# A change to a kernel

A Trainium2 kernel in raw Bass. Each change is traced through the code before it is run; then its result is given, and at the end why.

## The inputs

From the reference program:

~~~python
kernel_name = 'mk_adaln_ffn_d2_seqx_r8_3f1e5d'
~~~

The reference program's inputs, by name, type and shape:

~~~text
x: float32 [64, 32, 512]
itok_B_78_3631: int32 [64]
itok_B_2_6: int32 [64]
L0_cond_log_dt: float32 [32]
L0_cond_C: float32 [32, 64, 2]
L0_cond_log_A_real: float32 [32, 64]
L0_cond_A_imag: float32 [32, 64]
L0_cond_D: float32 [32]
L0_ffn_w1: float32 [1792, 512]
L0_ffn_w1_scale: float32 [14, 4]
L0_ffn_w3: float32 [1792, 512]
L0_ffn_w3_scale: float32 [14, 4]
L0_ffn_w2: float32 [512, 1792]
L0_ffn_w2_scale: float32 [4, 14]
L1_cond_W_gate: float32 [1376, 512]
L1_cond_W_up: float32 [1376, 512]
L1_cond_W_down: float32 [512, 1376]
L1_cond_A_gate: float32 [1, 16, 16, 512]
L1_cond_B_gate: float32 [1, 16, 1376, 16]
L1_cond_A_up: float32 [1, 16, 16, 512]
L1_cond_B_up: float32 [1, 16, 1376, 16]
L1_cond_A_down: float32 [1, 16, 16, 1376]
L1_cond_B_down: float32 [1, 16, 512, 16]
L1_ffn_W: float32 [512, 512]
L1_ffn_b: float32 [512]
~~~

## The kernel

This version passes the check below. Parts that the changes do not touch are left out, as marked.

~~~python
from contextlib import ExitStack
import numpy as np
import concourse.bass as bass
from concourse import mybir
F32 = mybir.dt.float32
F32R = mybir.dt.float32r
BF16 = mybir.dt.bfloat16
I32 = mybir.dt.int32
ALU = mybir.AluOpType
ACT = mybir.ActivationFunctionType
AX = mybir.AxisListType
P = 128
BATCH, HEADS, L = 64, 32, 512
TOK = BATCH * HEADS
KB = L // P
NT = 4
TT = TOK // NT
HPT = HEADS // NT
BPT = BATCH // NT
F0, F1 = 1792, 1376
NF0 = F0 // P
NF1 = -(-F1 // P)
NC0 = NF0 // 2
NC1 = -(-NF1 // 2)
EXP, RANK = 16, 16
GB = P // RANK
NG = BATCH // GB
NSUB = TOK // P
GT = GB * HEADS
NSTATE = 64
NA, NB = 16, 32
KROW = L + P
YD = 3
MAGIC = float(3 << 22)
LN2_HI, LN2_LO = 0.693359375, -2.12194440e-4
LOG2E = 1.4426950408889634
TWO_PI = 6.283185
EPS = 1e-5
def bc(ap, dim, n):
    ap = ap.unsqueeze(dim)
    shape = list(ap.shape)
    shape[dim] = n
    return ap.to_broadcast(shape)
def build(nc, x_t, par, d_row, length, idx, w0, sc0, w1, tab_a, tab_l, tab_bd, wq, bias, rowbase, out):
    with ExitStack() as top:
        scope = [top]
        def sb(name, shape, dt=F32):
            return scope[0].enter_context(nc.sbuf_tensor(name, shape, dt))
        def sem(name):
            return top.enter_context(nc.semaphore(name))
        krev = nc.dram_tensor("krev", (HEADS, KROW), F32, kind="Internal").ap()
        ps_gu = [top.enter_context(nc.psum_tensor(f"ps_gu{i}", [P, 512], F32))[:] for i in range(3)]
        ps_d = top.enter_context(nc.psum_tensor("ps_d", [P, 4, 512], F32))
        ps_t = top.enter_context(nc.psum_tensor("ps_t", [P, 512], F32))
        G_BANK, U_BANK = (0, 2), (1, 0)
        acc = sb("acc", [P, KB, TOK])
        a_hi = sb("a_hi", [P, KB, TOK], F32R)
# ... lines 58 to 62 left out
            dn_f = sb("dn_f", [P, 4, L])
# ... lines 64 to 66 left out
        raw = sb("raw", [P, 2, 3, L])
# ... lines 68 to 71 left out
        ident_f = sb("ident_f", [P, P])
# ... lines 73 to 84 left out
        def by_head(t):
            return t[:].rearrange("p k (b h) -> p k b h", h=HEADS)
        def past(eng, s, n):
            if not (isinstance(n, int) and n == 0):
                eng.wait_ge(s, n)
        def mm3(pe, out_ap, st_hi, st_lo, mv_hi, mv_lo, start, stop, skip=False):
            pe.matmul(out_ap, st_hi, mv_hi, start=start, stop=False, skip_group_check=skip)
            pe.matmul(out_ap, st_hi, mv_lo, start=False, stop=False, skip_group_check=skip)
            return pe.matmul(out_ap, st_lo, mv_hi, start=False, stop=stop, skip_group_check=skip)
# ... lines 94 to 106 left out
        s_ev, s_evk, s_x1h, s_x1l = sem("s_ev"), sem("s_evk"), sem("s_x1h"), sem("s_x1l")
# ... lines 108 to 115 left out
        e_b, e_cc, e_qm, e_wp, e_wm, e_wq, e_ss, e_am, e_rt, e_cl, e_qb, e_tp, e_qt = (sem(n) for n in (
            "e_b", "e_cc", "e_qm", "e_wp", "e_wm", "e_wq", "e_ss", "e_am", "e_rt", "e_cl", "e_qb", "e_tp", "e_qt"))
        e_w = [sem(f"e_w{i}") for i in range(2)]
        e_zf, e_xs, e_xt, e_y, e_yb, e_gb, e_op, e_od, e_out = (sem(n) for n in (
            "e_zf", "e_xs", "e_xt", "e_y", "e_yb", "e_gb", "e_op", "e_od", "e_out"))
        ss, am, ra, cc, dq = (sb(n, [P, NSUB]) for n in ("ss", "am", "ra", "cc", "dq"))
        with ExitStack() as layer0:
# ... lines 123 to 148 left out
            S = sb("S", [P, HEADS, NA])
# ... lines 150 to 173 left out
        zf = z_new[:, :, 0:2 * TT]
        qb = z_new[:].bitcast(BF16)[:, :, 4 * TT:6 * TT]
# ... lines 176 to 183 left out
        ad_lo = sb("ad_lo", [P, 2, 2 * P], F32R)
        b_lo = sb("b_lo", [P, 2, 2, 2 * P], F32R)
        with ExitStack() as last_stage:
            scope[0] = last_stage
            gb = sb("gb", [P, YD, L])
        scope[0] = top
        td = sb("td", [P, TOK])
        CL = NC0 + NC1 - 1
        M1, ML = NC0 * NT, CL * NT
        RL = ML - M1
        tdm = s_act[:, 1]
        bd_raw = raw[:, 1, 0:2]
        bd_hi = gu_hi[:, 1].rearrange("p a k n -> p a (k n)")
        bd_lo = gu_lo[:, 1].rearrange("p a k n -> p a (k n)")
        bias_sb = raw[:, 1, 2]
        x_sum = [dn_f[:, 1], dn_f[:, 3]]
        w_q = raw[:, 0, 0:2].rearrange("p a n -> p (a n)").bitcast(BF16).rearrange("p (k n) -> p k n", n=L)
        w_blk = [raw[:, i, 2] for i in range(2)]
        ps_y = [ps_gu[1], ps_gu[0]]
        q_bank = [ps_gu[2].bitcast(BF16), ps_t[:].bitcast(BF16)]
        o_rows = out.rearrange("b h n -> (b h) n")
        def x_tile(a, t, k):
            return a[:, k, :, t * HPT:(t + 1) * HPT]
        def lanes(t):
            return t[:, 0:2].rearrange("p a n -> p (a n)")
        def b_rows(f):
            return lr_raw[:, :, f * 2 * P:(f + 1) * 2 * P]
        def gather(pool, dst, table, group):
            return pool.indirect_dma_start(out=dst, out_offset=None, in_=table,
                                           in_offset=bass.IndirectOffsetOnAxis(ap=group, axis=0))
        with nc.Block() as block:
            @block.sync
            def _(sp):
# ... lines 217 to 221 left out
                for f in range(2):
                    sp.dma_start(raw[:, f].rearrange("p a n -> p (a n)"), w0[f]).then_inc(s_raw0[f], 16)
                sp.dma_start(acc[:], x_t).then_inc(s_x, 16)
                sp.dma_start(rowb[:], rowbase).then_inc(s_rb, 16)
# ... lines 226 to 241 left out
                def weights(c):
                    for f in range(2):
                        sp.wait_ge(s_wlg[f], c)
                        sp.wait_ge(s_wld[f], c)
                        sp.dma_start(raw[:, f].rearrange("p a n -> p (a n)"),
                                     w0[bass.ds(c * 2 + f, 1)].rearrange("a p n -> p (a n)")).then_inc(s_raw0[f], 16)
# ... lines 248 to 256 left out
                for f in range(2):
                    sp.wait_ge(s_wlg[f], NC0)
                    sp.wait_ge(s_wld[f], NC0)
                    sp.dma_start(raw[:, f].rearrange("p a n -> p (a n)"), w1[f]).then_inc(s_raw0[f], 16)
                with sp.Fori(NC0, CL) as c:
                    for f in range(2):
# ... lines 263 to 269 left out
                for k in range(KB):
                    if k >= 2:
                        sp.wait_ge(e_wq, k - 1)
                    sp.dma_start(w_blk[k % 2], wq[:, k]).then_inc(e_w[k % 2], 16)
                sp.wait_ge(e_wq, KB)
                sp.dma_start(bias_sb, bass.AP(tensor=bias.tensor, offset=0, ap=[[0, P], [1, L]])).then_inc(e_b, 16)
                for s in range(NSUB):
                    if s % 4 == 3:
# ... lines 278 to 283 left out
            def _(pool):
# ... lines 285 to 298 left out
                def link(ins):
                    pool_chain[0] += 1
                    ins.then_inc(s_plink, 1)
                    pool.wait_ge(s_plink, pool_chain[0])
                def ts(o, i, a, b, op0, op1=None):
                    link(pool.tensor_scalar(o, i, a, b, op0, op1) if op1 is not None
                         else pool.tensor_scalar(o, i, a, 0.0, op0, ALU.add))
                def tt(o, i, j, op):
                    link(pool.tensor_tensor(o, i, j, op))
                def stt(o, i, s, j, op0, op1):
                    ts(t2, i, s, None, op0)
                    tt(o, t2, j, op1)
                def poly_expm1(p, r):
                    ts(p, r, 1.0 / 5040, None, ALU.mult)
                    for c in (1.0 / 720, 1.0 / 120, 1.0 / 24, 1.0 / 6, 0.5, 1.0):
                        stt(p, p, c, r, ALU.add, ALU.mult)
# ... lines 315 to 363 left out
                pool.affine_select(out=lm, in_=lm, compare_op=ALU.is_ge, fill=0.0, base=RANK - 1,
                                   pattern=[[RANK, GB], [0, HEADS]], channel_multiplier=-1).then_inc(s_grid, 1)
                pool.memset(ident_f[:], 0.0).then_inc(s_id, 1)
                pool.wait_ge(s_id, 1)
                pool.affine_select(out=ident_f[:], in_=ident_f[:], compare_op=ALU.not_equal, fill=1.0, base=0,
# ... lines 369 to 386 left out
                def step(t):
                    for g in range(2):
                        gather(pool, lr_raw[:, g], tab_l, rows[:, 2 * t + g:2 * t + g + 1]).then_inc(r_l, 16)
                def lora_down_rows(t):
                    for g in range(2):
                        gather(pool, bd_raw[:, g], tab_bd, rows0[:, 2 * t + g:2 * t + g + 1]).then_inc(r_bd, 16)
# ... lines 393 to 403 left out
                        pool.sem_inc(r_turn, 1)
                        step(t)
                    pool.wait_ge(r_l, c * (32 * NT) + 32 * (NT - M1))
                    pool.sem_inc(r_turn, 1)
                    pool.tensor_scalar(rows[:], rows[:], float(EXP * RANK), 0.0, ALU.add, ALU.add).then_inc(r_next, 1)
                    pool.wait_ge(r_next, c + (1 - NC0))
                    pool.wait_ge(r_bl, c * NT + (NT - M1))
                    pool.wait_ge(r_lt, c * NT + (NT - M1))
                    pool.sem_inc(r_turn, 1)
                    step(0)
                pool.wait_ge(s_wlg[1], CL + 1)
                pool.wait_ge(s_wld[1], CL + 1)
                lora_down_rows(0)
                def x_sums(first, end):
                    for s in range(first, end):
                        if s >= 2:
                            pool.wait_ge(e_xt, s - 1)
                        sl = slice(s * P, (s + 1) * P)
                        pool.tensor_tensor(x_sum[s % 2].rearrange("p (k n) -> p k n", k=KB), a_hi[:, :, sl].bitcast(F32),
                                           a_lo[:, :, sl].bitcast(F32), ALU.add).then_inc(e_xs, 1)
                for t in range(1, NT):
                    pool.wait_ge(r_bl, RL + t)
                    pool.wait_ge(r_lt, RL + t)
                    step(t)
                    if t == 2:
                        pool.wait_ge(s_d[1], ML)
                    if t >= 2:
                        x_sums(4 * t - 8, 4 * t - 4)
                    pool.wait_ge(r_bdl, t)
                    lora_down_rows(t)
                x_sums(8, NSUB)
                for s in range(NSUB):
                    if s % 4 == 3:
                        continue
                    pool.wait_ge(e_gb, s + 1)
                    pool.wait_ge(s_ev, ML + s // 4 + 1)
                    pool.tensor_tensor(z[:, s], z[:, s], gb[:, s % YD], ALU.add).then_inc(e_op, 1)
            @block.tensor
            def _(pe):
                pe.wait_ge(s_sf, 4)
                pe.wait_ge(s_grid, 2)
                for t in range(NT):
                    pe.matmul(pk[:, t], onehot[:], dm[:, t * HPT:(t + 1) * HPT, :], start=True, stop=True)
                    for h in range(HPT):
                        last = pe.matmul(pk[:, t, h, :], S[:, t * HPT + h, :], Fm[:, t * HPT + h, :], start=False, stop=True,
                                         skip_group_check=True)
                    last.then_inc(s_kp, 1)
                pe.wait_ge(s_x, 16)
                pe.wait_ge(s_id, 2)
                def conv(t):
                    if t:
                        pe.wait_ge(s_T, 16 * (t + 1))
                    for q in range(4):
# ... lines 457 to 464 left out
                        for i in range(2):
                            hh = 2 * q + i
                            for d in range(KB):
                                last = pe.matmul(bank[:, i, d:KB, :], toep[:, hh, L - P * (d + 1):L - P * d],
                                                 acc4[:, 0:KB - d, :, t * HPT + hh], start=(d == 0), stop=True,
                                                 skip_group_check=True)
                        last.then_inc(s_conv, 1)
                def chunk(c, first, last_chunk):
                    for t in range(NT):
# ... lines 474 to 476 left out
                        for f in range(2):
# ... lines 478 to 481 left out
                            for k in range(KB):
                                mv = (a_hi4[:, k, :, t * HPT:(t + 1) * HPT], a_lo4[:, k, :, t * HPT:(t + 1) * HPT])
                                last = mm3(pe, ps_gu[G_BANK[f]], gu_hi[:, f, 0, k], gu_lo[:, f, 0, k], *mv,
                                           start=(k == 0), stop=(k == KB - 1))
                            last.then_inc(s_g[f], 1)
                            if f:
                                pe.wait_ge(s_silu[0], m + 1)
                            elif not (first and t == 0):
                                pe.wait_ge(s_mul[0], m)
                            for k in range(KB):
                                mv = (a_hi4[:, k, :, t * HPT:(t + 1) * HPT], a_lo4[:, k, :, t * HPT:(t + 1) * HPT])
                                last = mm3(pe, ps_gu[U_BANK[f]], gu_hi[:, f, 1, k], gu_lo[:, f, 1, k], *mv,
                                           start=(k == 0), stop=(k == KB - 1))
                            last.then_inc(s_u[f], 1)
                        if first and t + 1 < NT:
                            conv(t + 1)
# ... lines 498 to 512 left out
                def transposes(u, n):
                    pe.wait_ge(c_a[u], n * 16 + 16)
                    past(pe, c_al[u], n)
                    for j in range(2 * KB):
                        last = pe.transpose(a_bank[u][:, j * P:(j + 1) * P], ar_raw[:, u, j * P:(j + 1) * P], ident_f[:])
                    last.then_inc(c_tr[u], 1)
                def pair(i, last_pair):
                    for u in range(2):
# ... lines 521 to 528 left out
                        for w in range(2):
                            for k in range(KB):
                                if first and u == 0 and w == 0:
                                    pe.wait_ge(s_x1l, KB * (NT - 1) + k + 1)
                                last = mm3(pe, t_bank[u][:, w], ar_hi[:, u, w * KB + k], ar_lo[:, u, w * KB + k],
                                           a_hi[:, k, at], a_lo[:, k, at], start=(k == 0), stop=(k == KB - 1), skip=True)
                        last.then_inc(c_tp[u], 1)
                pe.wait_ge(s_ev, M1)
                transposes(0, 0)
                pair(0, False)
# ... lines 539 to 541 left out
                def gate_up(bank, w, f, slot, t, b_ready):
                    at = slice(t * TT, (t + 1) * TT)
                    for k in range(KB):
                        mm3(pe, bank, gu_hi[:, f, w, k], gu_lo[:, f, w, k], a_hi[:, k, at], a_lo[:, k, at],
                            start=(k == 0), stop=(k == KB - 1))
                    pe.wait_ge(r_bl, b_ready)
                    for g in range(2):
                        at = slice((2 * t + g) * GT, (2 * t + g + 1) * GT)
                        wn = slice(w * P, (w + 1) * P)
                        last = mm3(pe, bank[:, g * GT:(g + 1) * GT], b_hi[:, slot, g, wn], b_lo[:, slot, g, wn],
                                   t_hi[:, w, at], t_lo[:, w, at], start=False, stop=True, skip=True)
                    return last
                def transposes(bank, nf, r):
                    pe.wait_ge(r_l, r * 32 + 32)
                    for f in range(nf):
                        for g in range(2):
                            last = pe.transpose(bank[:, (2 * f + g) * P:(2 * f + g + 1) * P],
                                                lr_raw[:, g, (4 + f) * P:(5 + f) * P], ident_f[:])
                    last.then_inc(r_lt, 1)
                def down(nf, c, t, m):
                    for f in range(nf):
                        if t == 0:
                            pe.wait_ge(s_wld[f], c + 1)
                        pe.wait_ge(s_hl[f], m + 1)
                        if f == 0:
                            pe.wait_ge(s_ev, m)
                        for s in range(4):
                            sl = slice(s * P, (s + 1) * P)
                            last = mm3(pe, ps_d[:, s], h_hi[:, f, sl], h_lo[:, f, sl], dn_hi[:, f], dn_lo[:, f],
                                       start=(f == 0), stop=(f == nf - 1 and nf == 2), skip=True)
                    last.then_inc(s_d[1], 1)
                def lora_hidden(slots, m):
                    for f, slot in enumerate(slots):
                        pe.wait_ge(s_hl[f], m + 1)
                        for g in range(2):
                            sl = slice(g * P, (g + 1) * P)
                            last = mm3(pe, ps_t[:, g * GT:(g + 1) * GT], ad_hi[:, slot, sl], ad_lo[:, slot, sl],
                                       h_hi[:, f, g * GT:(g + 1) * GT], h_lo[:, f, g * GT:(g + 1) * GT],
                                       start=(f == 0 and g == 0), stop=(f == len(slots) - 1), skip=True)
                    last.then_inc(q_td, 1)
                pe.sem_inc(q_td, 1)
                with pe.Fori(NC0, CL) as c:
# ... lines 584 to 593 left out
                            else:
                                pe.wait_ge(s_mul[0], m)
                            gate_up(ps_gu[U_BANK[f]], 1, f, f, t, r + 1).then_inc(s_u[f], 1)
                            if f == 0:
                                pe.wait_ge(q_tev, r + 1)
                                transposes(ps_t, 2, r)
                        down(2, c, t, m)
                        pe.wait_ge(r_adl, r + 1)
                        lora_hidden((0, 1), m)
                def x_rows(t):
                    pe.wait_ge(e_zf, t + 1)
                    for s in range(4):
                        pe.wait_ge(e_xs, 4 * t + s + 1)
                        for k in range(KB):
                            sl = slice(k * P, (k + 1) * P)
                            last = pe.transpose(ps_d[:, s, sl], x_sum[s % 2][:, sl], ident_f[:])
                        last.then_inc(e_xt, 1)
                def quantised(t):
                    pe.wait_ge(r_adl, RL + min(t + 3, NT))
                    pe.wait_ge(q_tev, RL + (t + 3, t + 3, NT + 1, NT + 1)[t])
                    for j in range(2):
                        if t:
                            pe.wait_ge(e_qt, 2 * t - 1 + j)
                        pe.wait_ge(e_qb, 4 * t + 2 * j + 2)
                        for n in range(2 * KB):
                            last = pe.transpose(q_bank[j][:, n * P:(n + 1) * P], qb[:, j, n * P:(n + 1) * P], ident_b[:])
                        last.then_inc(e_tp, 1)
                def ahead(t):
                    m = ML + t
                    if t == 0:
                        pe.wait_ge(s_wlg[0], CL + 1)
# ... lines 625 to 644 left out
                def products(first, end):
                    for s in range(first, end):
                        t = s // 4
                        pe.wait_ge(e_qt, s // 2 + 1)
                        if s >= 2:
                            pe.wait_ge(e_yb, s - 1)
                        for k in range(KB):
                            at = (s % 2) * L + k * P
                            last = pe.matmul(ps_y[s % 2], q_t[:, (s % 4) // 2, t, at:at + P], w_q[:, k],
                                             start=(k == 0), stop=(k == KB - 1))
                        last.then_inc(e_y, 1)
                ahead(0)
                for t in range(NT):
# ... lines 658 to 668 left out
                    if t == NT - 1:
                        pe.wait_ge(e_wq, KB)
                        pe.wait_ge(s_mul[0], ML + NT)
                        pe.wait_ge(s_silu[0], ML + NT)
                        products(0, 2)
                    down(1, CL, t, m)
                    pe.wait_ge(r_tdl, t + 1)
                    pe.wait_ge(r_bdl, t + 1)
                    for s in range(4):
                        sl = slice(s * P, (s + 1) * P)
                        last = mm3(pe, ps_d[:, s], h_hi[:, 1, sl], h_lo[:, 1, sl], bd_hi[:, s // 2], bd_lo[:, s // 2],
                                   start=False, stop=True, skip=True)
                    last.then_inc(q_bd, 1)
                products(2, 3)
                quantised(2)
# ... lines 684 to 688 left out
            def _(act):
# ... lines 690 to 702 left out
                def conv_high(t):
                    for q in range(4):
                        h0 = t * HPT + 2 * q
                        act.wait_ge(s_cmul, 4 * t + q + 1)
                        act.activation(a_hi4[:, :, :, h0:h0 + 2].rearrange("p k b h -> p h k b"),
                                       ytmp[:, q % 2].rearrange("p h (k b) -> p h k b", k=KB), ACT.Copy).then_inc(s_yhi, 1)
# ... lines 709 to 746 left out
                def split(u, n):
                    act.wait_ge(c_tr[u], n + 1)
                    past(act, c_tp[u], n)
                    act.activation(ar_hi[:, u].rearrange("p k n -> p (k n)"), a_bank[u], ACT.Copy).then_inc(c_ah[u], 1)
                def pair(i, last_pair):
                    for u in range(2):
                        if not (last_pair and u):
                            split(1 - u, i + u)
                        act.wait_ge(c_tm[u], i + 1)
                        act.activation(t_hi[:, :, bass.ds(i * (2 * GT) + u * GT, GT)],
                                       tm[:, u].rearrange("p (a n) -> p a n", a=2), ACT.Copy).then_inc(c_th[u], 1)
                split(0, 0)
                pair(0, False)
# ... lines 760 to 762 left out
                def gate(f, m):
                    act.wait_ge(s_g[f], m + 1)
                    act.wait_ge(s_hl[f], m)
                    act.activation(s_act[:, f], ps_gu[G_BANK[f]], ACT.Silu).then_inc(s_silu[f], 1)
                def hidden_high(f, m, r):
                    act.wait_ge(s_mul[f], m + 1)
                    act.wait_ge(s_d[1], m)
                    act.wait_ge(q_td, r + 1)
                    act.activation(h_hi[:, f], s_act[:, f], ACT.Copy).then_inc(s_hh[f], 1)
                def down_rows(bank, slots, r):
                    act.wait_ge(r_lt, r + 1)
                    n = 2 * P * len(slots)
                    act.activation(ad_hi[:, slots[0]:slots[-1] + 1].rearrange("p f n -> p (f n)"), bank[:, 0:n],
                                   ACT.Copy).then_inc(r_adh, 1)
                def b_split(r):
                    act.wait_ge(r_l, r * 32 + 32)
                    for f in range(2):
                        act.activation(b_hi[:, f], b_rows(f), ACT.Copy).then_inc(r_bh, 1)
                act.wait_ge(c_tp[0], NG // 2)
                b_split(0)
                with act.Fori(NC0, CL) as c:
                    for t in range(NT):
# ... lines 785 to 787 left out
                        for f in range(2):
# ... lines 789 to 793 left out
                            if last_tile:
                                act.wait_ge(s_raw0[f], c * 16 + 32)
                                act.wait_ge(s_u[f], m + 1)
                                act.activation(gu_hi[:, f].rearrange("p a k n -> p (a k n)"), lanes(raw[:, f]),
                                               ACT.Copy).then_inc(s_whg[f], 1)
                        act.wait_ge(s_u[1], m + 1)
                        b_split(r + 1)
                        if last_tile:
                            act.wait_ge(s_d[1], m + 1)
                            for f in range(2):
                                act.activation(dn_hi[:, f], raw[:, f, 2], ACT.Copy).then_inc(s_whd[f], 1)
                def b_split_last(t):
                    act.wait_ge(r_l, (RL + t) * 32 + 32)
                    if t >= 2:
                        act.wait_ge(s_u[0], ML + t - 1)
                    act.activation(b_hi[:, t % 2], b_rows(0), ACT.Copy).then_inc(r_bh, 1)
                def bd_split(t):
                    act.wait_ge(r_bd, (t + 1) * 32)
                    act.wait_ge(s_u[1], ML)
                    if t:
                        act.wait_ge(q_bd, t)
                    act.activation(bd_hi, bd_raw, ACT.Copy).then_inc(r_bdh, 1)
                def statistics(t):
                    act.wait_ge(e_zf, t + 1)
                    for i in range(4):
                        s = 4 * t + i
                        if s >= 2:
                            act.wait_ge(e_ss, s - 1)
                        act.activation(junk[:, s % 2], zf[:, i // 2, (i % 2) * L:(i % 2 + 1) * L], ACT.Square,
                                       accum_out=ss[:, s:s + 1]).then_inc(e_ss, 1)
                    act.wait_ge(e_ss, 4 * t + 4)
                    act.activation(ra[:, 4 * t:4 * t + 4], ss[:, 4 * t:4 * t + 4], ACT.Sqrt, scale=1.0 / L,
                                   bias=epsb[:]).then_inc(e_rt, 1)
                def to_bf16(t, subs):
                    for i in subs:
                        v = zf[:, i // 2, (i % 2) * L:(i % 2 + 1) * L]
                        if i == subs[0]:
                            act.wait_ge(e_cc, t + 1)
                            for n in subs:
                                vn = zf[:, n // 2, (n % 2) * L:(n % 2 + 1) * L]
                                act.activation(vn, vn, ACT.Copy, scale=cc[:, 4 * t + n:4 * t + n + 1], bias=MAGIC).then_inc(e_qm, 1)
                        act.wait_ge(e_cl, 4 * t + i + 1)
                        if t == 0:
                            act.wait_ge(s_u[0], ML + 3)
                        else:
                            act.wait_ge(e_tp, 2 * t)
                        at = slice((i % 2) * L, (i % 2 + 1) * L)
                        act.activation(qb[:, i // 2, at], v, ACT.Copy, bias=-MAGIC).then_inc(e_qb, 1)
                def keep_quantised(t):
                    for j in range(2):
                        act.wait_ge(e_tp, 2 * t + j + 1)
                        act.activation(q_t[:, j, t], q_bank[j], ACT.Copy).then_inc(e_qt, 1)
                def start(t):
                    gate(0, ML + t)
                    act.wait_ge(q_td, RL + t if t >= 2 else RL + 1)
                    down_rows(ps_gu[2], (t % 2,), RL + t)
                start(0)
                hidden_high(0, ML, RL)
                b_split_last(1)
                bd_split(0)
                start(1)
                for t in range(NT):
                    act.wait_ge(r_tdm, t + 1)
                    if t:
                        act.wait_ge(q_bd, t)
                    act.activation(h_hi[:, 1], tdm, ACT.Copy).then_inc(r_tdh, 1)
                    if t + 1 < NT:
                        hidden_high(0, ML + t + 1, RL + t + 1)
                    if t + 2 < NT:
                        b_split_last(t + 2)
                    if t:
                        to_bf16(t - 1, (2, 3))
                    if t + 1 < NT:
                        bd_split(t + 1)
                    if t >= 2:
                        keep_quantised(t - 1)
                    statistics(t)
                    if t == 1:
                        keep_quantised(0)
                    if t + 2 < NT:
                        start(t + 2)
                    if t + 1 < NT:
                        to_bf16(t, (0, 1))
                def gelu(first, end):
                    for s in range(first, end):
                        act.wait_ge(e_yb, s + 1)
                        if s >= YD:
                            v = s - YD
                            if v % 4 == 3:
                                act.wait_ge(e_od, v // 4 + 1)
                            else:
                                act.wait_ge(e_op, v - v // 4 + 1)
                        act.activation(gb[:, s % YD], yb[:, s % YD], ACT.Gelu).then_inc(e_gb, 1)
                gelu(0, YD)
                to_bf16(3, (0, 1, 2, 3))
                keep_quantised(3)
                gelu(YD, NSUB)
            @block.vector
            def _(dve):
                def link(ins):
                    chain[0] += 1
                    ins.then_inc(s_chain, 1)
                    dve.wait_ge(s_chain, chain[0])
                def ts(o, i, a, b, op0, op1=None):
                    link(dve.tensor_scalar(o, i, a, b, op0, op1) if op1 is not None
                         else dve.tensor_scalar(o, i, a, None, op0))
                def tt(o, i, j, op):
                    link(dve.tensor_tensor(o, i, j, op))
                def stt(o, i, s, j, op0, op1):
                    link(dve.scalar_tensor_tensor(out=o, in0=i, scalar=s, in1=j, op0=op0, op1=op1))
                def poly_expm1(p, r):
                    ts(p, r, 1.0 / 5040, None, ALU.mult)
                    for c in (1.0 / 720, 1.0 / 120, 1.0 / 24, 1.0 / 6, 0.5, 1.0):
                        stt(p, p, c, r, ALU.add, ALU.mult)
                def exp32(o, i, n):
                    xc, k, r, p = (t[:, 0:n] for t in tmp)
                    ki = kint[:, 0:n]
                    ts(xc, i, -87.0, 88.0, ALU.max, ALU.min)
                    ts(k, xc, LOG2E, MAGIC, ALU.mult, ALU.add)
                    ts(k, k, MAGIC, None, ALU.subtract)
                    stt(r, k, -LN2_HI, xc, ALU.mult, ALU.add)
                    stt(r, k, -LN2_LO, r, ALU.mult, ALU.add)
                    poly_expm1(p, r)
                    ts(ki, k, 127.0, float(1 << 23), ALU.add, ALU.mult)
                    stt(o, p, 1.0, ki.bitcast(F32), ALU.add, ALU.mult)
# ... lines 919 to 973 left out
                def low_half(t, q):
                    j = 4 * t + q
                    h0 = t * HPT + 2 * q
                    dve.wait_ge(s_yhi, j + 1)
                    hv = a_hi4[:, :, :, h0:h0 + 2].rearrange("p k b h -> p h k b").bitcast(F32)
                    dve.tensor_tensor(a_lo4[:, :, :, h0:h0 + 2].rearrange("p k b h -> p h k b"),
                                      ytmp[:, q % 2].rearrange("p h (k b) -> p h k b", k=KB), hv, ALU.subtract).then_inc(s_ylo, 1)
                def masked(t):
                    for q in range(4):
                        dve.wait_ge(s_conv, 4 * t + q + 1)
                        if 4 * t + q >= 2:
                            dve.wait_ge(s_yhi, 4 * t + q - 1)
                            dve.wait_ge(s_ylo, 4 * t + q - 1)
                        dve.tensor_tensor(ytmp[:, q % 2], conv_bank[q % 2].rearrange("p (i n) -> p i n", i=2),
                                          bc(cmask[:].rearrange("p k b -> p (k b)"), 1, 2), ALU.mult).then_inc(s_cmul, 1)
                        if q:
                            low_half(t, q - 1)
                    low_half(t, 3)
# ... lines 992 to 1044 left out
                def split(u, n):
                    dve.wait_ge(c_ah[u], n + 1)
                    dve.tensor_tensor(ar_lo[:, u].rearrange("p k n -> p (k n)"), a_bank[u],
                                      ar_hi[:, u].rearrange("p k n -> p (k n)").bitcast(F32), ALU.subtract).then_inc(c_al[u], 1)
                def pair(i, last_pair):
                    for u in range(2):
                        if not (last_pair and u):
                            split(1 - u, i + u)
                        dve.wait_ge(c_tp[u], i + 1)
                        past(dve, c_tl[u], i)
                        dve.tensor_tensor(tm[:, u].rearrange("p (a n) -> p a n", a=2), t_bank[u],
                                          bc(lmask[:], 1, 2), ALU.mult).then_inc(c_tm[u], 1)
                        dve.wait_ge(c_th[u], i + 1)
                        at = bass.ds(i * (2 * GT) + u * GT, GT)
                        dve.tensor_tensor(t_lo[:, :, at], tm[:, u].rearrange("p (a n) -> p a n", a=2),
                                          t_hi[:, :, at].bitcast(F32), ALU.subtract).then_inc(c_tl[u], 1)
# ... lines 1061 to 1065 left out
                def link(ins):
                    chain[0] += 1
                    ins.then_inc(s_chain, 1)
                    dve.wait_ge(s_chain, chain[0])
                def up(f, m):
                    dve.wait_ge(s_u[f], m + 1)
                    dve.wait_ge(s_silu[f], m + 1)
                    dve.tensor_tensor(s_act[:, f], s_act[:, f], ps_gu[U_BANK[f]], ALU.mult).then_inc(s_mul[f], 1)
                def hidden_low(f, m):
                    dve.wait_ge(s_hh[f], m + 1)
                    dve.tensor_tensor(h_lo[:, f], s_act[:, f], h_hi[:, f].bitcast(F32), ALU.subtract).then_inc(s_hl[f], 1)
                def down_rows(bank, slots, r):
                    dve.wait_ge(r_adh, r + 1)
                    n = 2 * P * len(slots)
                    sl = slice(slots[0], slots[-1] + 1)
                    dve.tensor_tensor(ad_lo[:, sl].rearrange("p f n -> p (f n)"), bank[:, 0:n],
                                      ad_hi[:, sl].rearrange("p f n -> p (f n)").bitcast(F32), ALU.subtract).then_inc(r_adl, 1)
                def td_add(t, r):
                    dve.wait_ge(q_td, r + 2)
                    ts = td[:, t * TT:(t + 1) * TT]
                    dve.tensor_tensor(ts, ts, ps_t[:], ALU.add).then_inc(q_tev, 1)
                def b_split(n):
                    for f in range(2):
                        dve.wait_ge(r_bh, n + f + 1)
                        ins = dve.tensor_tensor(b_lo[:, f], b_rows(f), b_hi[:, f].bitcast(F32), ALU.subtract)
                        ins.then_inc(r_bl, 1) if f else ins.then_inc(r_bl0, 1)
# ... lines 1092 to 1094 left out
                with dve.Fori(NC0, CL) as c:
                    for t in range(NT):
# ... lines 1097 to 1111 left out
                        zt = z[:, 4 * t:4 * t + 4]
                        dve.tensor_tensor(zt, zt, ps_d[:], ALU.add).then_inc(s_ev, 1)
                        td_add(t, r)
                        if last_tile:
# ... lines 1116 to 1119 left out
                def b_split_last(t):
                    dve.wait_ge(r_bh, 2 * RL + 2 + t)
                    dve.tensor_tensor(b_lo[:, t % 2], b_rows(0), b_hi[:, t % 2].bitcast(F32), ALU.subtract).then_inc(r_bl, 1)
                def bd_split(t):
                    dve.wait_ge(r_bdh, t + 1)
                    dve.tensor_tensor(bd_lo, bd_raw, bd_hi.bitcast(F32), ALU.subtract).then_inc(r_bdl, 1)
                def ternary(k):
                    w = w_blk[k % 2]
                    dve.wait_ge(e_w[k % 2], 16 * (k // 2 + 1))
                    link(dve.tensor_scalar(w, w, w_inv[:], MAGIC, ALU.mult, ALU.add))
                    link(dve.tensor_scalar(w, w, MAGIC, 1.0, ALU.subtract, ALU.min))
                    dve.tensor_scalar(w_q[:, k], w, -1.0, None, ALU.max).then_inc(e_wq, 1)
                def factors(t):
                    q = slice(4 * t, 4 * t + 4)
                    dve.wait_ge(e_rt, t + 1)
                    link(dve.reciprocal(ra[:, q], ra[:, q]))
                    link(dve.tensor_tensor(am[:, q], am[:, q], ra[:, q], ALU.mult))
                    link(dve.tensor_scalar(am[:, q], am[:, q], EPS, None, ALU.max))
                    link(dve.reciprocal(cc[:, q], am[:, q]))
                    dve.scalar_tensor_tensor(out=cc[:, q], in0=cc[:, q], scalar=127.0, in1=ra[:, q],
                                             op0=ALU.mult, op1=ALU.mult).then_inc(e_cc, 1)
                    link(dve.tensor_scalar(dq[:, q], am[:, q], wm[:], 1.0 / 127, ALU.mult, ALU.mult))
                def clip(t, subs):
                    for i in subs:
                        v = zf[:, i // 2, (i % 2) * L:(i % 2 + 1) * L]
                        dve.wait_ge(e_qm, 4 * t + i + 1)
                        dve.tensor_scalar(v, v, MAGIC + 127.0, MAGIC - 128.0, ALU.min, ALU.max).then_inc(e_cl, 1)
                def finish(t):
                    dve.wait_ge(q_bd, t + 1)
                    if t:
                        dve.wait_ge(e_qb, 4 * t)
                    zt = z[:, 4 * t:4 * t + 4]
                    zv = zf.rearrange("p j (i n) -> p j i n", n=L)
                    dve.tensor_tensor(zv, zt.rearrange("p (j i) n -> p j i n", i=2),
                                      ps_d[:].rearrange("p (j i) n -> p j i n", i=2), ALU.add).then_inc(e_zf, 1)
                    if t + 1 < NT:
                        bd_split(t + 1)
                    dve.wait_ge(e_zf, t + 1)
                    dve.tensor_reduce(am[:, 4 * t:4 * t + 4].rearrange("p (j i) -> p j i", i=2), zv, AX.X, ALU.max,
                                      apply_absolute_value=True).then_inc(e_am, 1)
                    dve.wait_ge(e_xt, 4 * t + 4)
                    dve.tensor_tensor(zt.rearrange("p (j i) n -> p j i n", i=2), zv,
                                      ps_d[:].rearrange("p (j i) n -> p j i n", i=2), ALU.add).then_inc(s_ev, 1)
                def logits(first, end):
                    for s in range(first, end):
                        dve.wait_ge(e_y, s + 1)
                        if s >= YD:
                            dve.wait_ge(e_gb, s - YD + 1)
                        dve.scalar_tensor_tensor(out=yb[:, s % YD], in0=ps_y[s % 2], scalar=dq[:, s:s + 1], in1=bias_sb,
                                                 op0=ALU.mult, op1=ALU.add).then_inc(e_yb, 1)
                        v = s - YD + 1
                        if v >= 0 and v % 4 == 3:
                            whole(v)
                def whole(s):
                    dve.wait_ge(e_gb, s + 1)
                    dve.tensor_tensor(z[:, s], z[:, s], gb[:, s % YD], ALU.add).then_inc(e_od, 1)
                dve.wait_ge(e_wp, 1)
                link(dve.tensor_scalar(wm[:], ps_gu[2][:, 0:1], 1.0 / (L * L), EPS, ALU.mult, ALU.max))
                dve.reciprocal(w_inv[:], wm[:]).then_inc(e_wm, 1)
# ... lines 1179 to 1186 left out
                for t in range(NT):
# ... lines 1188 to 1193 left out
                    if t:
                        dve.wait_ge(r_tdl, t)
                    dve.tensor_tensor(tdm.rearrange("p (g n) -> p g n", g=2),
                                      td[:, t * TT:(t + 1) * TT].rearrange("p (g n) -> p g n", g=2),
                                      bc(lmask[:], 1, 2), ALU.mult).then_inc(r_tdm, 1)
                    dve.wait_ge(r_tdh, t + 1)
                    dve.tensor_tensor(h_lo[:, 1], tdm, h_hi[:, 1].bitcast(F32), ALU.subtract).then_inc(r_tdl, 1)
                    if t + 1 < NT:
                        hidden_low(0, m + 1)
                    if t + 2 < NT:
                        b_split_last(t + 2)
                    if t == 0:
                        for k in range(2, KB):
                            ternary(k)
                    else:
                        clip(t - 1, (2, 3))
                    if t == NT - 1:
                        dve.wait_ge(e_b, 16)
                        logits(0, 2)
                    finish(t)
                    if t + 1 < NT:
                        factors(t)
                        clip(t, (0, 1))
                logits(2, YD)
                factors(3)
                clip(3, (0, 1, 2, 3))
                logits(YD, NSUB)
                whole(NSUB - 1)
def kernel(**inputs):
    import concourse.bacc as bacc
    from concourse.bass_utils import run_bass_kernel_spmd
    a = {k: np.asarray(v) for k, v in inputs.items()}
    def stack2(v):
        return np.concatenate([v, v], axis=0)
    def padded(v, axis, n):
        shape = list(v.shape)
        shape[axis] = n
        w = np.zeros(shape, v.dtype)
        w[tuple(slice(0, k) for k in v.shape)] = v
        return w
    def by_block(w, rows_reversed):
        w = w.reshape(-1, P, KB, P)
        if rows_reversed:
            w = w[..., ::-1]
        return w.transpose(0, 3, 2, 1).reshape(-1, P, KB * P)
    def slots(gate, up, down, rows_reversed):
        return np.stack([by_block(gate, rows_reversed), by_block(up, rows_reversed),
                         down.reshape(L, -1, P).transpose(1, 2, 0)], axis=2).reshape(-1, P, 3 * L)
    lay = {
        "x_t": a["x"].reshape(TOK, L).T.reshape(KB, P, TOK).transpose(1, 0, 2),
        "par": stack2(np.stack([np.broadcast_to(a["L0_cond_log_dt"][None, :], (NSTATE, HEADS)),
                                a["L0_cond_log_A_real"].T, a["L0_cond_A_imag"].T,
                                a["L0_cond_C"][..., 0].T, a["L0_cond_C"][..., 1].T], axis=1)),
        "d_row": a["L0_cond_D"][None, :],
        "length": a["itok_B_78_3631"],
        "idx": a["itok_B_2_6"],
        "w0": slots(a["L0_ffn_w1"], a["L0_ffn_w3"], a["L0_ffn_w2"], True),
        "sc0": np.concatenate([a["L0_ffn_w1_scale"], a["L0_ffn_w3_scale"], a["L0_ffn_w2_scale"].T], axis=1),
        "w1": slots(padded(a["L1_cond_W_gate"], 0, 2 * NC1 * P), padded(a["L1_cond_W_up"], 0, 2 * NC1 * P),
                    padded(a["L1_cond_W_down"], 1, 2 * NC1 * P), False),
        "tab_a": np.stack([a["L1_cond_A_gate"][0], a["L1_cond_A_up"][0]], axis=2).reshape(EXP * RANK, 2 * L),
        "tab_l": np.concatenate([
            padded(np.stack([a["L1_cond_B_gate"][0], a["L1_cond_B_up"][0]], axis=1), 2, 2 * NC1 * P)
            .reshape(EXP, 2, NC1, 2, P, RANK).transpose(2, 0, 5, 3, 1, 4).reshape(NC1, EXP, RANK, 4 * P),
            padded(a["L1_cond_A_down"][0], 2, 2 * NC1 * P)
            .reshape(EXP, RANK, NC1, 2 * P).transpose(2, 0, 1, 3)], axis=3).reshape(NC1 * EXP * RANK, 6 * P),
        "tab_bd": a["L1_cond_B_down"][0].transpose(0, 2, 1).reshape(EXP * RANK, L),
        "wq": a["L1_ffn_W"].T.reshape(KB, P, L).transpose(1, 0, 2),
        "bias": a["L1_ffn_b"][None, :],
        "rowbase": np.repeat((np.arange(P)[:, None] % RANK).astype(np.int32), NG, axis=1),
    }
    nc = bacc.Bacc("TRN2", target_bir_lowering=False, num_devices=1)
    arrays, args = {}, []
    for name, v in lay.items():
        v = np.ascontiguousarray(v)
        arrays["in_" + name] = v
        args.append(nc.dram_tensor("in_" + name, v.shape, mybir.dt.from_np(v.dtype), kind="ExternalInput").ap())
    args.append(nc.dram_tensor("out_0", (BATCH, HEADS, L), F32, kind="ExternalOutput").ap())
    build(nc, *args)
    r = run_bass_kernel_spmd(nc, [arrays], core_ids=[0])
    return r.results[0]["out_0"]
~~~

## The check

Each version is built for the chip and then run in the instruction-level simulator with its race detector on. The run must end, and the outputs must be finite and agree with the reference within bounds. A version can fail by a data race, a semaphore race, a deadlock, NaN or inf, wrong values, a read of memory that it has not written, or a refusal by the build. The simulator fills memory that was never written with NaN and refuses most reads of bytes that still belong to an earlier tile.

## Change 1, to the kernel above

~~~diff
--- before.py
+++ after.py
@@ -196,7 +196,7 @@
         bd_hi = gu_hi[:, 1].rearrange("p a k n -> p a (k n)")
         bd_lo = gu_lo[:, 1].rearrange("p a k n -> p a (k n)")
         bias_sb = raw[:, 1, 2]
-        x_sum = [dn_f[:, 1], dn_f[:, 3]]
+        x_sum = [dn_f[:, 1], dn_f[:, 3], raw[:, 0, 2]]
         w_q = raw[:, 0, 0:2].rearrange("p a n -> p (a n)").bitcast(BF16).rearrange("p (k n) -> p k n", n=L)
         w_blk = [raw[:, i, 2] for i in range(2)]
         ps_y = [ps_gu[1], ps_gu[0]]
@@ -416,10 +416,12 @@
                 lora_down_rows(0)
                 def x_sums(first, end):
                     for s in range(first, end):
-                        if s >= 2:
-                            pool.wait_ge(e_xt, s - 1)
+                        if s >= 3:
+                            pool.wait_ge(e_xt, s - 2)
+                        elif s == 2:
+                            pool.wait_ge(e_wq, KB)
                         sl = slice(s * P, (s + 1) * P)
-                        pool.tensor_tensor(x_sum[s % 2].rearrange("p (k n) -> p k n", k=KB), a_hi[:, :, sl].bitcast(F32),
+                        pool.tensor_tensor(x_sum[s % 3].rearrange("p (k n) -> p k n", k=KB), a_hi[:, :, sl].bitcast(F32),
                                            a_lo[:, :, sl].bitcast(F32), ALU.add).then_inc(e_xs, 1)
                 for t in range(1, NT):
                     pool.wait_ge(r_bl, RL + t)
@@ -606,7 +608,7 @@
                         pe.wait_ge(e_xs, 4 * t + s + 1)
                         for k in range(KB):
                             sl = slice(k * P, (k + 1) * P)
-                            last = pe.transpose(ps_d[:, s, sl], x_sum[s % 2][:, sl], ident_f[:])
+                            last = pe.transpose(ps_d[:, s, sl], x_sum[(4 * t + s) % 3][:, sl], ident_f[:])
                         last.then_inc(e_xt, 1)
                 def quantised(t):
                     pe.wait_ge(r_adl, RL + min(t + 3, NT))
@@ -824,21 +826,23 @@
                     act.wait_ge(e_ss, 4 * t + 4)
                     act.activation(ra[:, 4 * t:4 * t + 4], ss[:, 4 * t:4 * t + 4], ACT.Sqrt, scale=1.0 / L,
                                    bias=epsb[:]).then_inc(e_rt, 1)
-                def to_bf16(t, subs):
-                    for i in subs:
-                        v = zf[:, i // 2, (i % 2) * L:(i % 2 + 1) * L]
-                        if i == subs[0]:
-                            act.wait_ge(e_cc, t + 1)
-                            for n in subs:
-                                vn = zf[:, n // 2, (n % 2) * L:(n % 2 + 1) * L]
-                                act.activation(vn, vn, ACT.Copy, scale=cc[:, 4 * t + n:4 * t + n + 1], bias=MAGIC).then_inc(e_qm, 1)
+                def z_sub(i):
+                    return zf[:, i // 2, (i % 2) * L:(i % 2 + 1) * L]
+                def scaled(t):
+                    act.wait_ge(e_cc, t + 1)
+                    act.wait_ge(s_ev, ML + t + 1)
+                    for i in range(4):
+                        act.activation(z_sub(i), z_sub(i), ACT.Copy, scale=cc[:, 4 * t + i:4 * t + i + 1],
+                                       bias=MAGIC).then_inc(e_qm, 1)
+                def to_bf16(t):
+                    for i in range(4):
                         act.wait_ge(e_cl, 4 * t + i + 1)
                         if t == 0:
                             act.wait_ge(s_u[0], ML + 3)
                         else:
                             act.wait_ge(e_tp, 2 * t)
                         at = slice((i % 2) * L, (i % 2 + 1) * L)
-                        act.activation(qb[:, i // 2, at], v, ACT.Copy, bias=-MAGIC).then_inc(e_qb, 1)
+                        act.activation(qb[:, i // 2, at], z_sub(i), ACT.Copy, bias=-MAGIC).then_inc(e_qb, 1)
                 def keep_quantised(t):
                     for j in range(2):
                         act.wait_ge(e_tp, 2 * t + j + 1)
@@ -862,7 +866,7 @@
                     if t + 2 < NT:
                         b_split_last(t + 2)
                     if t:
-                        to_bf16(t - 1, (2, 3))
+                        to_bf16(t - 1)
                     if t + 1 < NT:
                         bd_split(t + 1)
                     if t >= 2:
@@ -873,7 +877,7 @@
                     if t + 2 < NT:
                         start(t + 2)
                     if t + 1 < NT:
-                        to_bf16(t, (0, 1))
+                        scaled(t)
                 def gelu(first, end):
                     for s in range(first, end):
                         act.wait_ge(e_yb, s + 1)
@@ -884,8 +888,10 @@
                             else:
                                 act.wait_ge(e_op, v - v // 4 + 1)
                         act.activation(gb[:, s % YD], yb[:, s % YD], ACT.Gelu).then_inc(e_gb, 1)
-                gelu(0, YD)
-                to_bf16(3, (0, 1, 2, 3))
+                gelu(0, 1)
+                scaled(3)
+                gelu(1, YD)
+                to_bf16(3)
                 keep_quantised(3)
                 gelu(YD, NSUB)
             @block.vector
@@ -1157,9 +1163,13 @@
                     dve.wait_ge(e_zf, t + 1)
                     dve.tensor_reduce(am[:, 4 * t:4 * t + 4].rearrange("p (j i) -> p j i", i=2), zv, AX.X, ALU.max,
                                       apply_absolute_value=True).then_inc(e_am, 1)
+                    if t == NT - 1:
+                        factors(t)
                     dve.wait_ge(e_xt, 4 * t + 4)
                     dve.tensor_tensor(zt.rearrange("p (j i) n -> p j i n", i=2), zv,
                                       ps_d[:].rearrange("p (j i) n -> p j i n", i=2), ALU.add).then_inc(s_ev, 1)
+                    if t < NT - 1:
+                        factors(t)
                 def logits(first, end):
                     for s in range(first, end):
                         dve.wait_ge(e_y, s + 1)
@@ -1206,17 +1216,13 @@
                         for k in range(2, KB):
                             ternary(k)
                     else:
-                        clip(t - 1, (2, 3))
+                        clip(t - 1, range(4))
                     if t == NT - 1:
                         dve.wait_ge(e_b, 16)
                         logits(0, 2)
                     finish(t)
-                    if t + 1 < NT:
-                        factors(t)
-                        clip(t, (0, 1))
+                clip(3, range(4))
                 logits(2, YD)
-                factors(3)
-                clip(3, (0, 1, 2, 3))
                 logits(YD, NSUB)
                 whole(NSUB - 1)
 def kernel(**inputs):
~~~

### Trace

1. Hunks in order.
 - `x_sum` gains a third entry `raw[:, 0, 2]`.
 - `x_sums` (Pool) rotates by `s % 3`, waits `e_xt` at s - 2 for s >= 3, and `e_wq` at KB for s == 2.
 - `x_rows` (PE) reads `x_sum[(4 * t + s) % 3]`.
 - ACT: `to_bf16(t, subs)` becomes `scaled(t)` (four `zf` scalings, waits `e_cc`, `s_ev`, incs `e_qm`) and `to_bf16(t)` (four casts into `qb`, waits `e_cl`, `e_tp`, incs `e_qb`).
 - ACT loop: `to_bf16(t - 1)` and `scaled(t)`; tail: `gelu(0, 1)`, `scaled(3)`, `gelu(1, YD)`, `to_bf16(3)`, `keep_quantised(3)`.
 - DVE `finish`: `factors(t)` moves inside, before the `e_xt` wait at t = 3 and after the `s_ev` add otherwise.
 - DVE loop: `clip(t - 1, range(4))`; tail `clip(3, range(4))` precedes `logits(2, YD)`.

2. Third buffer: who else uses `raw[:, 0, 2]`? It is `w_blk[0]`, loaded for k = 0 and k = 2 and read by `ternary(0)` and `ternary(2)`. `w_q` is `raw[:, 0, 0:2]`, `bias_sb` is `raw[:, 1, 2]`, and `bd_raw` is `raw[:, 1, 0:2]`, so none overlaps. The last DMA into it is k = 2, waited by `dve.wait_ge(e_w[k % 2], 16 * (k // 2 + 1))` at 32. `ternary` ends with `.then_inc(e_wq, 1)` on its last read of `w`. Four increments make KB = 4, and all come from one engine in order. Pool's `e_wq` wait at s == 2 therefore follows DMA, both scratch writes and the last read. The earlier down-weight use of the slot precedes the wq load in SP order with its waits. Definitions of names such as `junk` and `yb` are left out; the printed lines show no other user.

3. Rotation by hand. s = 0 goes to `dn_f[:, 1]`, 1 to `dn_f[:, 3]`, 2 to raw. s = 3 reuses entry 0 and waits `e_xt` 1, the transposes of s = 0. s = 8 (entry 2) waits 6, which includes s = 5. s = 15 (entry 0) waits 13, which includes s = 12. PE at t = 2, s = 0 reads (8) % 3 = 2 after `e_xs` 9, matching. `e_xt` rises once per subtile in PE order, so the write-after-read hazard is closed.

4. Does the new Pool wait on `e_wq` 4 make a cycle? Pool reaches it at its t = 2, after `step(2)` and `s_d[1]` ML. DVE runs `ternary(2)` and `ternary(3)` in iteration 0, after `b_split_last(2)`. That needs ACT's `b_split_last(2)`, which waits `r_l` from `step(2)`, already issued. Formerly s = 2 waited `e_xt` 1, which needs `e_zf` 1 from `finish(0)`, later on DVE than both ternaries. The new wait is met earlier than the old one.

5. `scaled(t)` writes `zf` in place. Readers to clear are ACT's statistics (same engine, with `act.wait_ge(e_ss, 4 * t + 4)`), DVE's `tensor_reduce`, and DVE's add into z. For t < 3 `e_cc` follows the add in DVE order. For t = 3 `e_cc` precedes the add, and the new `act.wait_ge(s_ev, ML + t + 1)` covers it: the add is the increment to ML + 4. The reduction is before both. So no read of `zf` is overtaken.

6. `clip` and `to_bf16` counts. t = 1: `scaled(1)` takes `e_qm` 5..8; `clip(1)` waits 5..8 and gives `e_cl` 5..8; `to_bf16(1)` waits those, plus `e_tp` 2 (both transposes of t = 0, which free `qb`), and gives `e_qb` 5..8. `finish(2)` waits `e_qb` 8 before overwriting `zf`. PE's `quantised(1)` waits 6 and 8. For t = 0 the old `s_u[0]` ML + 3 wait remains. For t = 3 the numbers are 13..16 and `e_tp` 6. All agree.

7. Iterations 0 to 2: deadlock? `scaled(t)` at the end of ACT iteration t waits for `factors(t)`, the end of DVE iteration t. `factors(t)` needs `e_rt` t + 1 from `statistics(t)`, earlier on ACT. Then ACT iteration t + 1 waits `r_tdm`, issued early in DVE iteration t + 1 before `clip(t)`. `to_bf16(t)` sits after ACT's `hidden_high` and `b_split_last`, the feeds for DVE's `hidden_low` and `b_split_last` ahead of `clip(t)`. PE's `quantised(t)` needs `e_qb` 4t + 4, whose place on ACT is where the second old half stood, so its early half arriving later does not delay its end. The placement of `quantised(0)` and `quantised(1)` is left out, but the block had to wait for that same final count.

8. t = 3: can `factors(3)` inside `finish(3)` block? It waits `e_rt` 4, so ACT must pass `to_bf16(2)`, `keep_quantised(2)` and `statistics(3)`. `to_bf16(2)` needs `clip(2)`, before `finish(3)`. `keep_quantised(2)` needs `e_tp` 6 from `quantised(2)`, which follows `products(2, 3)` on PE: that needs only `e_yb` 1, given by `logits(0, 2)` before `finish(3)`. `statistics(3)` needs `e_zf` 4, incremented in `finish(3)` before `factors`.
 `x_rows(3)` cannot run before `e_zf` 4, hence not before `q_bd` 4, hence it lies after the printed `quantised(2)`, in lines 684 to 688. So DVE's old `e_xt` 16 wait already required `quantised(2)`. `e_rt` adds only ACT work with no later DVE input. No cycle here.

9. Tail. ACT: `gelu(0, 1)` needs `e_yb` 1, already present; `scaled(3)` needs `e_cc` 4 and `s_ev` ML + 4. DVE: after the add, `clip(3)` needs `e_qm` 16, then `logits(2, 3)` gives `e_yb` 3. ACT's `gelu(1, 3)` needs `e_yb` 2 and 3, after `scaled(3)`, so the chain moves forward. `to_bf16(3)` then finds `e_cl` 16 and `e_tp` 6. DVE's s = 3 needs `e_gb` 1, s = 5 needs 3 and, for `whole(3)`, 4, which follows `keep_quantised(3)` as before.
 Could PE hold `x_rows(3)` behind a product wanting `e_yb` 3? The earlier code already gave `e_yb` 3 only after `finish(3)`, so product 4 must follow `x_rows(3)`. `quantised(3)` needs `e_qb` 16, behind `e_yb` 3 on ACT in both forms. The hidden order stays feasible.

10. Same-engine hazards on DVE. In `factors(3)`, `am` from `tensor_reduce` is read after the linked `reciprocal` has completed. The Trainium skill's Vector page says a missing wait can make a same-engine read stale, and that an intervening op or a semaphore removes it; both exist here, and ScalarE and VectorE queues are strict FIFO. `dq` is linked before `logits` uses it. `whole(15)` reads z written by `finish(3)`: the `e_qm` wait in `clip(3)` follows ACT's wait on that add's `s_ev`, so the write has finished. `clip`'s own write is complete when ACT passes `e_cl`.

11. Operands: Pool writes SBUF only, with two SBUF inputs as before; PE transposes an F32 SBUF block from partition 0; ACT keeps the same scale pointer and biases. `factors` is defined before `finish` is called, and `range(4)` iterates like the tuple. No allocation grows.

12. Weighing: no fault emerged. The riskiest new access is `scaled(3)` overwriting `zf` now that `e_cc` 4 precedes DVE's last read. `act.wait_ge(s_ev, ML + t + 1)` closes it. The reused `raw[:, 0, 2]` is closed by `pool.wait_ge(e_wq, KB)`. Residual doubt lies in left-out aliases and PE tail lines. The forecast is a pass.

Verdict before the run: it passes the check (chance of passing: 87 in 100).

### Result

The version passed the check.

## Why change 1 passed

A near version failed with a data race:

~~~text
RaceCondition: Single-core race (core 0)
READ(dn_f) without proper synchronization with prior op WRITE(dn_f) which is Pool instruction #166, but this READ is only synchronized with Pool instructions through #164.
Prior Instruction I-523 :  PL TensorTensor wait:S[e_xt]>=4 out=[dt.float32@dn_f_set+512:[[2048, 128], [1, 512]]] in=[dt.float32@a_hi_set+768:[[8192, 128], [2048, 4], [1, 128]], dt.float32@a_lo_set+768:[[8192, 128], [2048, 4], [1, 128]]] op=AluOpType.add  update:S[e_xs]++1
[cut]
~~~

From that version to this one:

~~~diff
--- before.py
+++ after.py
@@ -609,5 +609,5 @@
                         for k in range(KB):
                             sl = slice(k * P, (k + 1) * P)
-                            last = pe.transpose(ps_d[:, s, sl], x_sum[s % 3][:, sl], ident_f[:])
+                            last = pe.transpose(ps_d[:, s, sl], x_sum[(4 * t + s) % 3][:, sl], ident_f[:])
                         last.then_inc(e_xt, 1)
                 def quantised(t):
~~~

The easiest place to break is the agreement between Pool's rotation and the PE's. Pool writes `x_sum[s % 3]` with `s` running from 0 to 15, while in `x_rows` the loop variable `s` runs only from 0 to 3 in each `t`. With two buffers the difference was invisible, because 4 is a multiple of 2. It is not a multiple of 3, so the line that holds is `x_sum[(4 * t + s) % 3]`.

The near version read `x_sum[s % 3]`. The message's write has input offset 768 = 6 × 128, so it is Pool's s = 6. Its entry is 6 % 3 = 0, `dn_f[:, 1]`, matching `dn_f_set+512`, and its wait is `e_xt` >= 4. The conflicting read is likely the PE's at t = 1, s = 0: it waits `e_xs` 5, fitting "through #164" if s = 4, 5, 6 are Pool #164 to #166. It should read entry 4 % 3 = 1 but took entry 0. The wait `e_xt` >= 4 covers the readers of s = 0 to 3, so nothing orders that read against the s = 6 write.

The deciding rule comes from the code: `e_xs` and `e_xt` order a buffer only when both sides give a subtile the same entry. The passing line does so for all 16 subtiles.

On a chip. No chip run of this version is shown, and a pass in the simulator leaves that open.

The trace in hindsight. Step 3 decided it: it compared the two rotations at t = 2, s = 0, where (8) % 3 = 2 follows `e_xs` 9, and checked the reuse waits at s = 3, 8 and 15. No step's conclusion is false, though step 8's "needs only `e_yb` 1" leaves out the wait on `e_qt` 2 in `products`, which `keep_quantised(0)` meets earlier on ACT. The pass settles for the simulator the doubts over the reuse of `raw[:, 0, 2]` after `e_wq`, the in-place `scaled(3)` behind `s_ev`, and the reordered tail. Steps 2, 7, 8 and 9 rested partly on left-out lines: other names over the raw slot, the placing of the early `quantised` calls, and the PE tail, which step 8 inferred from `e_zf`.

To carry over. When a rotating buffer's depth changes, check that writer and reader index it by the same global counter; a loop-local index that agreed because the inner trip count was a multiple of the old depth may not agree with the new one.
